# A change to a kernel

A Trainium2 kernel in raw Bass. Each change is traced through the code before it is run; then its result is given, and at the end why.

## The kernel

This version passes the check below.

~~~python
import concourse.bass as bass
from concourse import mybir
from contextlib import ExitStack
F32 = mybir.dt.float32
F32R = mybir.dt.float32r
U32 = mybir.dt.uint32
ALU = mybir.AluOpType
ACT = mybir.ActivationFunctionType
AX_X = mybir.AxisListType.X
P = 128
U_TILES = 3
X_SLOTS = 2
D_SLOTS = 5
D_LAG = 3
A_SLOTS = 4
PAIRS = 8
LOAD = 2 * PAIRS
E_SLOTS = 3
O_SLOTS = 4
AHEAD = 2
POOL_SPLITS = 7
EVEN, ODD = 0, 1
POOL_GATHER = 1040
SLACK = 1000
def plan_units(N, E):
    def first_pair(i):
        return i * (N - 1) - i * (i - 1) // 2
    def on_vector(cols):
        return 70 + 1.04 * cols
    units, loads = [], []
    tensor = vector = scalar = 0.0
    pool = N * 4 * POOL_GATHER
    for k in range(N // 2 - 1, -1, -1):
        tensor = max(tensor, 12e3 + (N - 2 * k) * 4 * POOL_GATHER)
        for at, j in enumerate(range(2 * k + 1, N, PAIRS)):
            for half in range(2):
                for side in (EVEN, ODD):
                    i = 2 * k + side
                    j0 = max(j, i + 1)
                    n = min(j + PAIRS, N) - j0
                    if n <= 0:
                        continue
                    if side == EVEN and at % 2 == 0 and half == 0:
                        width = min(LOAD, N - j) * E
                        loads.append({"k": k, "j": j, "first": len(units)})
                        scalar += 100 + 0.83 * width
                        if k < POOL_SPLITS:
                            pool += 120 + 2.08 * width
                        else:
                            vector += on_vector(width)
                    if at == 0 and half == 0:
                        scalar += 1.5e3 / 2
                        vector += 340 / 2
                    cols = 2 * n * E
                    tensor += cols * (0.84 if side == EVEN else 1.67)
                    vector = max(vector, tensor) + on_vector(cols)
                    if scalar < vector + SLACK:
                        by = "scalar"
                        scalar = max(scalar, vector) + 2 * n * 240
                    elif k < POOL_SPLITS and pool < vector + SLACK:
                        by = "pool"
                        pool = max(pool, vector) + 120 + 1.04 * cols
                        vector += on_vector(cols // 2)
                    else:
                        by = "vector"
                        vector += on_vector(cols)
                    units.append({"k": k, "side": side, "i": i, "j0": j0, "n": n, "half": half, "by": by,
                                  "load": len(loads) - 1, "col": (j0 - loads[-1]["j"]) * E,
                                  "pair": first_pair(i) + j0 - i - 1})
    for w, load in enumerate(loads):
        load["end"] = (loads[w + 1]["first"] if w + 1 < len(loads) else len(units))
    return units, loads
def pairwise_tower_kernel(nc, dense_ctx, ids, tables, param, W_top1, b_top1, W_top2, b_top2, W_top3, out):
    B, N = ids.shape
    E = tables[0].shape[1]
    BB = B // P
    NP = N * (N - 1) // 2
    DC = dense_ctx.shape[1]
    Z = NP + DC
    H1, H2 = W_top2.shape
    G = -(-Z // P)
    M1, M2 = H1 // P, H2 // P
    BANK = 512
    KS = N // 2
    LAST = G - 1
    assert BB == 4 and 2 * E == P and PAIRS * E == BANK and N % 2 == 0
    units, loads = plan_units(N, E)
    NU, NL = len(units), len(loads)
    steps = [[u for u in range(NU) if units[u]["k"] == k] for k in range(KS)]
    def done_by(engine, u):
        names = ("vector", "pool") if engine == "vector" else (engine,)
        return sum(1 for x in units[:u + 1] if x["by"] in names)
    def group_end(g):
        lo, hi = g * P, min((g + 1) * P, NP)
        return max(u for u in range(NU) if units[u]["pair"] < hi and units[u]["pair"] + units[u]["n"] > lo)
    def group_rows(g):
        return min(P, Z - g * P)
    def units_through(k):
        return sum(len(steps[x]) for x in range(k, KS))
    def x_event(k, side):
        return 2 * (KS - 1 - k) + side
    def pool_splits(w):
        return loads[w]["k"] < POOL_SPLITS
    def splits_by(pool, w):
        return sum(1 for x in range(w + 1) if pool_splits(x) == pool)
    def load_width(w):
        return min(LOAD, N - loads[w]["j"]) * E
    def place(k, back):
        return steps[k][max(0, len(steps[k]) - back)]
    split_at = {}
    for w in range(AHEAD, NL):
        first, end = loads[w - AHEAD]["first"], loads[w - AHEAD]["end"]
        split_at.setdefault(("high", first), []).append(w)
        split_at.setdefault(("low", min(first + 3, end - 1)), []).append(w)
    tower_at = {}
    for g in range(LAST, 0, -1):
        tower_at.setdefault(min(group_end(g) + 9, NU - 1), []).append(("group", g))
    for m in range(M1):
        tower_at.setdefault(min(group_end(1) + 12 + 3 * m, NU - 1), []).append(("part", m))
    with ExitStack() as ctx:
        def sb(name, shape, dt=F32):
            return ctx.enter_context(nc.sbuf_tensor(name, shape, dt))
        def ps(name, shape):
            return ctx.enter_context(nc.psum_tensor(name, shape, F32))
        def sem(name):
            return ctx.enter_context(nc.semaphore(name))
        rows_id = sb("rows_id", [P, BB, N], ids.dtype)
        emb = sb("emb", [P, BB, N, E])
        x_parts = sb("x_parts", [P, BB, 2, E], F32R)
        xT_even = sb("xT_even", [P, X_SLOTS, B], F32R)
        xT_odd = sb("xT_odd", [P, X_SLOTS, B])
        w_raw = sb("w_raw", [P, E_SLOTS, LOAD * E])
        w_high = sb("w_high", [P, E_SLOTS, LOAD * E], F32R)
        w_low = sb("w_low", [P, E_SLOTS, LOAD * E], F32R)
        w_odd = sb("w_odd", [P, O_SLOTS, LOAD * E])
        prod_v = sb("prod_v", [P, D_SLOTS, 2 * BANK])
        prod_s = sb("prod_s", [P, A_SLOTS, 2 * BANK])
        z = sb("z", [P, BB, Z])
        zT = sb("zT", [P, G, B])
        w1 = sb("w1", [P, G, H1])
        w2 = sb("w2", [P, M1, H2])
        w3 = sb("w3", [P, M2])
        b1 = sb("b1", [P, M1])
        b2 = sb("b2", [P, M2])
        h1 = sb("h1", [P, M1, B])
        h2 = sb("h2", [P, M2, B])
        yT = sb("yT", [1, B])
        ident = sb("ident", [P, P])
        upsum = [ps(f"upsum{t}", [P, 2, BANK]) for t in range(U_TILES)]
        tpsum = ps("tpsum", [P, B])
        mpsum = ps("mpsum", [P, B])
        ids_in = sem("ids_in")
        weights_in = sem("weights_in")
        dense_in = sem("dense_in")
        gathered = [sem(f"gathered{k}") for k in range(KS)]
        raw_in = [sem(f"raw_in{s}") for s in range(E_SLOTS)]
        odd_in = [sem(f"odd_in{s}") for s in range(O_SLOTS)]
        ident_zero = sem("ident_zero")
        ident_ready = sem("ident_ready")
        zeroed = sem("zeroed")
        high_ready = sem("high_ready")
        low_by_v = sem("low_by_v")
        low_by_p = sem("low_by_p")
        xh_ready = sem("xh_ready")
        xl_ready = sem("xl_ready")
        x_turned = sem("x_turned")
        x_ready = sem("x_ready")
        u_ready = sem("u_ready")
        multiplied = sem("multiplied")
        halved = sem("halved")
        reduced_v = sem("reduced_v")
        reduced_s = sem("reduced_s")
        m_ready = sem("m_ready")
        m_taken = sem("m_taken")
        l1_done = sem("l1_done")
        h1_sum = sem("h1_sum")
        h1_ready = sem("h1_ready")
        l2_done = sem("l2_done")
        h2_ready = sem("h2_ready")
        y_done = sem("y_done")
        y_ready = sem("y_ready")
        stored = sem("stored")
        WEIGHTS = 16 * 6
        def slot(u):
            by = units[u]["by"]
            cols = 2 * units[u]["n"] * E
            if by == "scalar":
                n = done_by("scalar", u) - 1
                return prod_s[:, n % A_SLOTS, 0:cols], n
            n = done_by("vector", u) - 1
            return prod_v[:, n % D_SLOTS, 0:cols], n
        def wait_low(eng, w):
            eng.wait_ge(low_by_p if pool_splits(w) else low_by_v, splits_by(pool_splits(w), w))
        def make_low(eng, w, done):
            eng.wait_ge(high_ready, w + 1)
            s, width = w % E_SLOTS, load_width(w)
            eng.tensor_tensor(w_low[:, s, 0:width], w_raw[:, s, 0:width], w_high[:, s, 0:width].bitcast(F32),
                              ALU.subtract).then_inc(done, 1)
        block = ctx.enter_context(nc.Block())
        @block.sync
        def _(sp):
            sp.dma_start(rows_id[:], ids.rearrange("(c p) f -> p c f", p=P)).then_inc(ids_in, 16)
            def first_pair(i, j):
                return i * (N - 1) - i * (i - 1) // 2 + j - i - 1
            def load(w):
                k, j = loads[w]["k"], loads[w]["j"]
                n = load_width(w) // E
                if w >= E_SLOTS:
                    wait_low(sp, w - E_SLOTS)
                for lo in (0, E):
                    at = first_pair(2 * k, j)
                    sp.dma_start(w_raw[lo:lo + E, w % E_SLOTS, 0:n * E],
                                 param[:, at:at + n, :].rearrange("e q f -> e (q f)")).then_inc(raw_in[w % E_SLOTS], 16)
                if w == 0:
                    sp.wait_ge(zeroed, 2)
                if w >= O_SLOTS:
                    sp.wait_ge(u_ready, loads[w - O_SLOTS]["end"])
                at = first_pair(2 * k + 1, j)
                sp.dma_start(w_odd[E:P, w % O_SLOTS, 0:n * E],
                             param[:, at:at + n, :].rearrange("e q f -> e (q f)")).then_inc(odd_in[w % O_SLOTS], 16)
            for w in range(E_SLOTS):
                load(w)
            sp.dma_start(z[:, :, NP:Z], dense_ctx.rearrange("(c p) d -> p c d", p=P)).then_inc(dense_in, 16)
            sp.dma_start(w1[:, 0:LAST, :], W_top1[0:LAST * P, :].rearrange("(g p) n -> p g n", p=P)).then_inc(weights_in, 16)
            sp.dma_start(w1[0:group_rows(LAST), LAST, :], W_top1[LAST * P:Z, :]).then_inc(weights_in, 16)
            sp.dma_start(w2[:], W_top2.rearrange("(m p) n -> p m n", p=P)).then_inc(weights_in, 16)
            sp.dma_start(w3[:], W_top3).then_inc(weights_in, 16)
            sp.dma_start(b1[:], b_top1).then_inc(weights_in, 16)
            sp.dma_start(b2[:], b_top2).then_inc(weights_in, 16)
            for w in range(E_SLOTS, NL):
                load(w)
            sp.wait_ge(y_ready, 1)
            sp.dma_start(out.rearrange("b o -> o b"), yT[:]).then_inc(stored, 16)
            sp.wait_ge(stored, 16)
        @block.gpsimd
        def _(pool):
            pool.memset(ident[:], 0.0).then_inc(ident_zero, 1)
            pool.wait_ge(ident_zero, 1)
            pool.affine_select(out=ident[:], in_=ident[:], compare_op=ALU.not_equal, fill=1.0, base=0,
                               pattern=[[-1, P]], channel_multiplier=1).then_inc(ident_ready, 1)
            pool.wait_ge(ids_in, 16)
            for k in range(KS - 1, -1, -1):
                for f in (2 * k + 1, 2 * k):
                    for c in range(BB):
                        pool.indirect_dma_start(
                            emb[:, c, f, :], None, tables[f],
                            bass.IndirectOffsetOnAxis(ap=rows_id[:, c, f:f + 1].bitcast(U32), axis=0),
                        ).then_inc(gathered[k], 16)
            for u in range(NU):
                for w in split_at.get(("low", u), []):
                    if pool_splits(w):
                        make_low(pool, w, low_by_p)
                d = units[u]
                if d["by"] == "pool":
                    pool.wait_ge(multiplied, u + 1)
                    p = slot(u)[0].rearrange("p (q h f) -> p q h f", h=2, f=E // 2)
                    pool.tensor_tensor(p[:, :, 0, :], p[:, :, 0, :], p[:, :, 1, :], ALU.add).then_inc(halved, 1)
        @block.tensor
        def _(pe):
            pe.wait_ge(ident_ready, 1)
            results = [0]
            def turn(k, side):
                e = x_event(k, side)
                if e:
                    pe.wait_ge(x_ready, e)
                if side == EVEN:
                    pe.wait_ge(xl_ready, KS - k)
                else:
                    pe.wait_ge(gathered[k], 16 * 2 * BB)
                for c in range(BB):
                    if side == EVEN:
                        src = x_parts[:, c, :, :].rearrange("p h e -> p (h e)").bitcast(F32)
                    else:
                        src = emb[:, c, 2 * k:2 * k + 2, :].rearrange("p f e -> p (f e)")
                    last = pe.transpose(tpsum[:, c * P:(c + 1) * P], src, ident[:])
                last.then_inc(x_turned, 1)
            def take_mpsum():
                if results[0]:
                    pe.wait_ge(m_taken, results[0])
                results[0] += 1
            def turn_group(g):
                u = group_end(g)
                if g == LAST:
                    pe.wait_ge(dense_in, 16)
                pe.wait_ge(reduced_v, done_by("vector", u))
                pe.wait_ge(reduced_s, done_by("scalar", u))
                take_mpsum()
                for c in range(BB):
                    last = pe.transpose(mpsum[0:group_rows(g), c * P:(c + 1) * P],
                                        z[:, c, g * P:g * P + group_rows(g)], ident[:])
                last.then_inc(m_ready, 1)
            def layer1_part(m):
                if m == 0:
                    pe.wait_ge(weights_in, WEIGHTS)
                take_mpsum()
                for g in range(LAST, 0, -1):
                    rows = group_rows(g)
                    last = pe.matmul(mpsum[:], w1[0:rows, g, m * P:(m + 1) * P], zT[0:rows, g, :],
                                     start=(g == LAST), stop=(g == 1))
                last.then_inc(m_ready, 1)
            turn(KS - 1, EVEN)
            turn(KS - 1, ODD)
            for u in range(NU):
                d = units[u]
                k, w = d["k"], d["load"]
                if k > 0 and u == place(k, 6):
                    turn(k - 1, EVEN)
                if k > 0 and u == place(k, 3):
                    turn(k - 1, ODD)
                if u == steps[k][0]:
                    pe.wait_ge(x_ready, x_event(k, ODD) + 1)
                if u == loads[w]["first"]:
                    wait_low(pe, w)
                    pe.wait_ge(odd_in[w % O_SLOTS], 16 * (w // O_SLOTS + 1))
                if u >= U_TILES:
                    pe.wait_ge(multiplied, u - U_TILES + 1)
                cols = slice(d["col"], d["col"] + d["n"] * E)
                for q in range(2):
                    c = 2 * d["half"] + q
                    tile = upsum[u % U_TILES][:, q, 0:d["n"] * E]
                    rows = slice(c * P, (c + 1) * P)
                    if d["side"] == EVEN:
                        pe.matmul(tile, xT_even[:, k % X_SLOTS, rows], w_high[:, w % E_SLOTS, cols], start=True, stop=False)
                        last = pe.matmul(tile, xT_even[:, k % X_SLOTS, rows], w_low[:, w % E_SLOTS, cols],
                                         start=False, stop=True)
                    else:
                        last = pe.matmul(tile, xT_odd[:, k % X_SLOTS, rows], w_odd[:, w % O_SLOTS, cols],
                                         start=True, stop=True)
                last.then_inc(u_ready, 1)
                for what, n in tower_at.get(u, []):
                    turn_group(n) if what == "group" else layer1_part(n)
            turn_group(0)
            pe.wait_ge(m_taken, results[0])
            pe.wait_ge(multiplied, NU)
            for m in range(M1):
                pe.matmul(upsum[m // 2][:, m % 2, :], w1[:, 0, m * P:(m + 1) * P], zT[:, 0, :],
                          start=True, stop=True).then_inc(l1_done, 1)
            for m in range(M1):
                pe.wait_ge(h1_ready, m + 1)
                for n in range(M2):
                    last = pe.matmul(upsum[2][:, n, :], w2[:, m, n * P:(n + 1) * P], h1[:, m, :],
                                     start=(m == 0), stop=(m == M1 - 1))
                    if m == M1 - 1:
                        last.then_inc(l2_done, 1)
            for n in range(M2):
                pe.wait_ge(h2_ready, n + 1)
                last = pe.matmul(mpsum[0:1, :], w3[:, n:n + 1], h2[:, n, :], start=(n == 0), stop=(n == M2 - 1))
            last.then_inc(y_done, 1)
        @block.vector
        def _(dve):
            dve.memset(w_odd[0:E, :, :], 0.0).then_inc(zeroed, 1)
            dve.memset(xT_odd[:], 0.0).then_inc(zeroed, 1)
            pending = []
            def reduce(u):
                d = units[u]
                ring, n = slot(u)
                c = 2 * d["half"]
                into = z[:, c:c + 2, d["pair"]:d["pair"] + d["n"]]
                if d["by"] == "pool":
                    dve.wait_ge(halved, sum(1 for x in units[:u + 1] if x["by"] == "pool"))
                    v = ring.rearrange("p (q h f) -> p q h f", h=2, f=E // 2)[:, :, 0, :]
                    v = v.rearrange("p (c q) f -> p c q f", c=2)
                else:
                    dve.wait_ge(multiplied, u + 1)
                    v = ring.rearrange("p (c q f) -> p c q f", c=2, f=E)
                dve.tensor_reduce(into, v, AX_X, ALU.add).then_inc(reduced_v, 1)
            def x_low(k):
                dve.wait_ge(gathered[k], 16 * 2 * BB)
                dve.wait_ge(xh_ready, KS - k)
                dve.tensor_tensor(x_parts[:, :, 1, :], emb[:, :, 2 * k, :], x_parts[:, :, 0, :].bitcast(F32),
                                  ALU.subtract).then_inc(xl_ready, 1)
            for w in range(AHEAD):
                make_low(dve, w, low_by_v)
            x_low(KS - 1)
            for u in range(NU):
                d = units[u]
                k = d["k"]
                if k > 0 and u == place(k, 8):
                    x_low(k - 1)
                for w in split_at.get(("low", u), []):
                    if not pool_splits(w):
                        make_low(dve, w, low_by_v)
                ring, n = slot(u)
                if d["by"] == "scalar":
                    if n >= A_SLOTS:
                        dve.wait_ge(reduced_s, n - A_SLOTS + 1)
                elif n >= D_SLOTS:
                    dve.wait_ge(reduced_v, n - D_SLOTS + 1)
                dve.wait_ge(u_ready, u + 1)
                c = 2 * d["half"]
                cols = d["n"] * E
                dve.tensor_tensor(ring.rearrange("p (c w) -> p c w", c=2), upsum[u % U_TILES][:, :, 0:cols],
                                  emb[:, c:c + 2, d["j0"]:d["j0"] + d["n"], :].rearrange("p c j f -> p c (j f)"),
                                  ALU.mult).then_inc(multiplied, 1)
                if d["by"] != "scalar":
                    pending.append(u)
                while pending and pending[0] <= u - D_LAG:
                    reduce(pending.pop(0))
            for u in pending:
                reduce(u)
            for m in range(M1):
                dve.wait_ge(l1_done, m + 1)
                if m == 0:
                    dve.wait_ge(m_taken, G + M1)
                dve.tensor_tensor(h1[:, m, :], upsum[m // 2][:, m % 2, :], h1[:, m, :], ALU.add).then_inc(h1_sum, 1)
        @block.scalar
        def _(act):
            taken = [0]
            def make_high(w):
                s, width = w % E_SLOTS, load_width(w)
                act.wait_ge(raw_in[s], 32 * (w // E_SLOTS + 1))
                if w >= E_SLOTS:
                    act.wait_ge(u_ready, loads[w - E_SLOTS]["end"])
                act.activation(w_high[:, s, 0:width], w_raw[:, s, 0:width], ACT.Copy).then_inc(high_ready, 1)
            def x_high(k):
                act.wait_ge(gathered[k], 16 * 2 * BB)
                if k < KS - 1:
                    act.wait_ge(x_turned, x_event(k + 1, EVEN) + 1)
                act.activation(x_parts[:, :, 0, :], emb[:, :, 2 * k, :], ACT.Copy).then_inc(xh_ready, 1)
            def copy_x(k, side):
                act.wait_ge(x_turned, x_event(k, side) + 1)
                if k + X_SLOTS < KS:
                    act.wait_ge(u_ready, units_through(k + X_SLOTS))
                if side == EVEN:
                    act.activation(xT_even[:, k % X_SLOTS, :], tpsum[:], ACT.Copy).then_inc(x_ready, 1)
                else:
                    act.activation(xT_odd[E:P, k % X_SLOTS, :], tpsum[E:P, :], ACT.Copy).then_inc(x_ready, 1)
            def copy_group(g):
                taken[0] += 1
                act.wait_ge(m_ready, taken[0])
                rows = group_rows(g)
                act.activation(zT[0:rows, g, :], mpsum[0:rows, :], ACT.Copy).then_inc(m_taken, 1)
            def copy_part(m):
                taken[0] += 1
                act.wait_ge(m_ready, taken[0])
                if m == 0:
                    act.wait_ge(weights_in, WEIGHTS)
                act.activation(h1[:, m, :], mpsum[:], ACT.Identity, bias=b1[:, m:m + 1]).then_inc(m_taken, 1)
            def reduce(u):
                d = units[u]
                ring = slot(u)[0]
                act.wait_ge(multiplied, u + 1)
                for r in range(2):
                    for q in range(d["n"]):
                        at = (r * d["n"] + q) * E
                        last = act.activation(ring[:, at:at + E], ring[:, at:at + E], ACT.Copy,
                                              accum_out=z[:, 2 * d["half"] + r, d["pair"] + q:d["pair"] + q + 1])
                last.then_inc(reduced_s, 1)
            for w in range(AHEAD):
                make_high(w)
            act.wait_ge(zeroed, 2)
            x_high(KS - 1)
            copy_x(KS - 1, EVEN)
            copy_x(KS - 1, ODD)
            for u in range(NU):
                k = units[u]["k"]
                if k > 0 and u == place(k, 8):
                    x_high(k - 1)
                for w in split_at.get(("high", u), []):
                    make_high(w)
                if k > 0 and u == place(k, 6):
                    copy_x(k - 1, EVEN)
                if k > 0 and u == place(k, 3):
                    copy_x(k - 1, ODD)
                if units[u]["by"] == "scalar":
                    reduce(u)
                for what, n in tower_at.get(u, []):
                    copy_group(n) if what == "group" else copy_part(n)
            copy_group(0)
            for m in range(M1):
                act.wait_ge(h1_sum, m + 1)
                act.activation(h1[:, m, :], h1[:, m, :], ACT.Relu).then_inc(h1_ready, 1)
            for n in range(M2):
                act.wait_ge(l2_done, n + 1)
                act.activation(h2[:, n, :], upsum[2][:, n, :], ACT.Relu, bias=b2[:, n:n + 1]).then_inc(h2_ready, 1)
            act.wait_ge(y_done, 1)
            act.activation(yT[:], mpsum[0:1, :], ACT.Copy).then_inc(y_ready, 1)
def kernel(**inputs):
    import numpy as np
    import concourse.bacc as bacc
    from concourse.bass_utils import run_bass_kernel_spmd
    nc = bacc.Bacc("TRN2", target_bir_lowering=False, num_devices=1)
    arrays = {}
    def give(name, a):
        a = np.ascontiguousarray(a)
        arrays[name] = a
        return nc.dram_tensor(name, a.shape, mybir.dt.from_np(a.dtype), kind="ExternalInput").ap()
    named = {n: give(n, inputs[n]) for n in ("dense_ctx", "ids", "W_top1", "W_top2")}
    for n in ("b_top1", "b_top2", "W_top3"):
        named[n] = give(n, np.asarray(inputs[n]).reshape(-1, P).T)
    n_fields = inputs["ids"].shape[1]
    tables = [give(f"tbl_{f}", inputs[f"tbl_{f}"]) for f in range(n_fields)]
    param = give("param", np.asarray(inputs["L0_rec_param"]).transpose(2, 1, 0))
    out = nc.dram_tensor("out", (inputs["ids"].shape[0], 1), F32, kind="ExternalOutput").ap()
    pairwise_tower_kernel(nc, tables=tables, param=param, out=out, **named)
    r = run_bass_kernel_spmd(nc, [arrays], core_ids=[0])
    return r.results[0]["out"]
~~~

## The check

Each version is built for the chip and then run in the instruction-level simulator with its race detector on. The run must end, and the outputs must be finite and agree with the reference within bounds. A version can fail by a data race, a semaphore race, a deadlock, NaN or inf, wrong values, a read of memory that it has not written, or a refusal by the build. The simulator fills memory that was never written with NaN and refuses most reads of bytes that still belong to an earlier tile. The race detector takes semaphore waits and drains, with what follows from them, as order. Queue order serves between TensorE's matmuls and transposes, except in the row-tile case below; on another engine it does not order a compute instruction's write after an earlier compute instruction's read, whatever the distance. It also counts as data races, when nothing orders them, two engines on one PSUM bank and 32-partition quadrant, reads included; two matmuls from different row tiles of one tiling mode into one bank and quadrant; and two Pool instructions in which different Q7 cores both read or both write the same 16 partitions, the cores being counted from each operand's start partition. A wait on an engine's compute instruction covers its earlier compute instructions. Most reads of SBUF or PSUM bytes last written under another tensor's name are refused, padding included.

## Change 1, to the kernel above

~~~diff
--- before.py
+++ after.py
@@ -9,66 +9,60 @@
 AX_X = mybir.AxisListType.X
 P = 128
 U_TILES = 3
-X_SLOTS = 2
+X_SLOTS = 3
 D_SLOTS = 5
 D_LAG = 3
 A_SLOTS = 4
 PAIRS = 8
 LOAD = 2 * PAIRS
-E_SLOTS = 3
-O_SLOTS = 4
-AHEAD = 2
-POOL_SPLITS = 7
-EVEN, ODD = 0, 1
+W_SLOTS = 4
+AHEAD = 3
+POOL_SPLITS = 16
+LATE_PLACES = 24
+XH_BACK, XL_BACK, TURN_BACK = 12, 9, 7
 POOL_GATHER = 1040
 SLACK = 1000
-def plan_units(N, E):
-    def first_pair(i):
-        return i * (N - 1) - i * (i - 1) // 2
+POOL_AT = 1.0
+def plan_units(N, E, BB):
     def on_vector(cols):
         return 70 + 1.04 * cols
     units, loads = [], []
     tensor = vector = scalar = 0.0
-    pool = N * 4 * POOL_GATHER
-    for k in range(N // 2 - 1, -1, -1):
-        tensor = max(tensor, 12e3 + (N - 2 * k) * 4 * POOL_GATHER)
-        for at, j in enumerate(range(2 * k + 1, N, PAIRS)):
-            for half in range(2):
-                for side in (EVEN, ODD):
-                    i = 2 * k + side
-                    j0 = max(j, i + 1)
-                    n = min(j + PAIRS, N) - j0
-                    if n <= 0:
-                        continue
-                    if side == EVEN and at % 2 == 0 and half == 0:
-                        width = min(LOAD, N - j) * E
-                        loads.append({"k": k, "j": j, "first": len(units)})
-                        scalar += 100 + 0.83 * width
-                        if k < POOL_SPLITS:
-                            pool += 120 + 2.08 * width
-                        else:
-                            vector += on_vector(width)
-                    if at == 0 and half == 0:
-                        scalar += 1.5e3 / 2
-                        vector += 340 / 2
-                    cols = 2 * n * E
-                    tensor += cols * (0.84 if side == EVEN else 1.67)
-                    vector = max(vector, tensor) + on_vector(cols)
-                    if scalar < vector + SLACK:
-                        by = "scalar"
-                        scalar = max(scalar, vector) + 2 * n * 240
-                    elif k < POOL_SPLITS and pool < vector + SLACK:
-                        by = "pool"
-                        pool = max(pool, vector) + 120 + 1.04 * cols
-                        vector += on_vector(cols // 2)
-                    else:
-                        by = "vector"
-                        vector += on_vector(cols)
-                    units.append({"k": k, "side": side, "i": i, "j0": j0, "n": n, "half": half, "by": by,
-                                  "load": len(loads) - 1, "col": (j0 - loads[-1]["j"]) * E,
-                                  "pair": first_pair(i) + j0 - i - 1})
+    pool = N * BB * POOL_GATHER * POOL_AT
+    for i in range(N - 2, -1, -1):
+        tensor = max(tensor, 12e3 + (N - i) * BB * POOL_GATHER)
+        scalar += 800
+        vector += 340
+        for j in range(i + 1, N, PAIRS):
+            n = min(PAIRS, N - j)
+            if (j - i - 1) % LOAD == 0:
+                width = min(LOAD, N - j) * E
+                loads.append({"i": i, "j": j, "first": len(units), "width": width})
+                scalar += 100 + 0.83 * width
+                if i < POOL_SPLITS:
+                    pool += 120 + 2.08 * width
+                else:
+                    vector += on_vector(width)
+            blocks = BB if 2 * n <= PAIRS else BB // 2
+            for c0 in range(0, BB, blocks):
+                cols = blocks * n * E
+                tensor += 0.84 * cols
+                vector = max(vector, tensor) + on_vector(cols)
+                if scalar < vector + SLACK:
+                    by = "scalar"
+                    scalar = max(scalar, vector) + blocks * n * 240
+                elif i < POOL_SPLITS and pool < vector + SLACK:
+                    by = "pool"
+                    pool = max(pool, vector) + 120 + 1.04 * cols
+                    vector += on_vector(cols // 2)
+                else:
+                    by = "vector"
+                    vector += on_vector(cols)
+                units.append({"i": i, "j0": j, "n": n, "c0": c0, "blocks": blocks, "by": by,
+                              "load": len(loads) - 1, "col": (j - loads[-1]["j"]) * E,
+                              "pair": i * (N - 1) - i * (i - 1) // 2 + j - i - 1})
     for w, load in enumerate(loads):
-        load["end"] = (loads[w + 1]["first"] if w + 1 < len(loads) else len(units))
+        load["end"] = loads[w + 1]["first"] if w + 1 < len(loads) else len(units)
     return units, loads
 def pairwise_tower_kernel(nc, dense_ctx, ids, tables, param, W_top1, b_top1, W_top2, b_top2, W_top3, out):
     B, N = ids.shape
@@ -81,12 +75,13 @@
     G = -(-Z // P)
     M1, M2 = H1 // P, H2 // P
     BANK = 512
-    KS = N // 2
+    FIRST = N - 2
     LAST = G - 1
-    assert BB == 4 and 2 * E == P and PAIRS * E == BANK and N % 2 == 0
-    units, loads = plan_units(N, E)
+    STAGES = [(LAST, 3), (2, 1)]
+    assert BB == 4 and 2 * E == P and PAIRS * E == BANK
+    units, loads = plan_units(N, E, BB)
     NU, NL = len(units), len(loads)
-    steps = [[u for u in range(NU) if units[u]["k"] == k] for k in range(KS)]
+    begins = [min(u for u in range(NU) if units[u]["i"] == i) for i in range(N - 1)]
     def done_by(engine, u):
         names = ("vector", "pool") if engine == "vector" else (engine,)
         return sum(1 for x in units[:u + 1] if x["by"] in names)
@@ -95,28 +90,41 @@
         return max(u for u in range(NU) if units[u]["pair"] < hi and units[u]["pair"] + units[u]["n"] > lo)
     def group_rows(g):
         return min(P, Z - g * P)
-    def units_through(k):
-        return sum(len(steps[x]) for x in range(k, KS))
-    def x_event(k, side):
-        return 2 * (KS - 1 - k) + side
+    def units_through(i):
+        return begins[i - 1] if i else NU
     def pool_splits(w):
-        return loads[w]["k"] < POOL_SPLITS
+        return loads[w]["i"] < POOL_SPLITS
     def splits_by(pool, w):
         return sum(1 for x in range(w + 1) if pool_splits(x) == pool)
-    def load_width(w):
-        return min(LOAD, N - loads[w]["j"]) * E
-    def place(k, back):
-        return steps[k][max(0, len(steps[k]) - back)]
+    def preparations(back):
+        at, unit = {}, 0
+        for i in range(FIRST - 1, -1, -1):
+            early = (back + 3) // 4 if i > LATE_PLACES else back
+            unit = max(unit, begins[i] - early, begins[i + 2] if i + 2 <= FIRST else 0)
+            at.setdefault(unit, []).append(i)
+        return at
+    high_at, low_at, turn_at = preparations(XH_BACK), preparations(XL_BACK), preparations(TURN_BACK)
     split_at = {}
     for w in range(AHEAD, NL):
         first, end = loads[w - AHEAD]["first"], loads[w - AHEAD]["end"]
         split_at.setdefault(("high", first), []).append(w)
-        split_at.setdefault(("low", min(first + 3, end - 1)), []).append(w)
+        split_at.setdefault(("low", min(first + 1, end - 1)), []).append(w)
     tower_at = {}
-    for g in range(LAST, 0, -1):
-        tower_at.setdefault(min(group_end(g) + 9, NU - 1), []).append(("group", g))
-    for m in range(M1):
-        tower_at.setdefault(min(group_end(1) + 12 + 3 * m, NU - 1), []).append(("part", m))
+    free = 0
+    for g in range(LAST, -1, -1):
+        if g > 0:
+            free = max(free, min(group_end(g) + 9, NU - 1))
+            tower_at.setdefault(free, []).append(("group", g, 0))
+            free += 1
+        for first, last in STAGES:
+            if g == last:
+                for m in range(M1):
+                    for x in range(first, last - 1, -1):
+                        free = min(free + 1, NU - 1)
+                        tower_at.setdefault(free, []).append(("product", m, x))
+                    tower_at.setdefault(free, []).append(("part", m, first))
+                free += 1
+    free = min(free, NU - 1)
     with ExitStack() as ctx:
         def sb(name, shape, dt=F32):
             return ctx.enter_context(nc.sbuf_tensor(name, shape, dt))
@@ -126,13 +134,11 @@
             return ctx.enter_context(nc.semaphore(name))
         rows_id = sb("rows_id", [P, BB, N], ids.dtype)
         emb = sb("emb", [P, BB, N, E])
-        x_parts = sb("x_parts", [P, BB, 2, E], F32R)
-        xT_even = sb("xT_even", [P, X_SLOTS, B], F32R)
-        xT_odd = sb("xT_odd", [P, X_SLOTS, B])
-        w_raw = sb("w_raw", [P, E_SLOTS, LOAD * E])
-        w_high = sb("w_high", [P, E_SLOTS, LOAD * E], F32R)
-        w_low = sb("w_low", [P, E_SLOTS, LOAD * E], F32R)
-        w_odd = sb("w_odd", [P, O_SLOTS, LOAD * E])
+        x_parts = sb("x_parts", [P, 2, BB, 2, E], F32R)
+        xT = sb("xT", [P, X_SLOTS, B], F32R)
+        w_raw = sb("w_raw", [P, W_SLOTS, LOAD * E])
+        w_high = sb("w_high", [P, W_SLOTS, LOAD * E], F32R)
+        w_low = sb("w_low", [P, W_SLOTS, LOAD * E], F32R)
         prod_v = sb("prod_v", [P, D_SLOTS, 2 * BANK])
         prod_s = sb("prod_s", [P, A_SLOTS, 2 * BANK])
         z = sb("z", [P, BB, Z])
@@ -152,12 +158,10 @@
         ids_in = sem("ids_in")
         weights_in = sem("weights_in")
         dense_in = sem("dense_in")
-        gathered = [sem(f"gathered{k}") for k in range(KS)]
-        raw_in = [sem(f"raw_in{s}") for s in range(E_SLOTS)]
-        odd_in = [sem(f"odd_in{s}") for s in range(O_SLOTS)]
+        gathered = [sem(f"gathered{f}") for f in range(N)]
+        raw_in = [sem(f"raw_in{s}") for s in range(W_SLOTS)]
         ident_zero = sem("ident_zero")
         ident_ready = sem("ident_ready")
-        zeroed = sem("zeroed")
         high_ready = sem("high_ready")
         low_by_v = sem("low_by_v")
         low_by_p = sem("low_by_p")
@@ -183,42 +187,35 @@
         WEIGHTS = 16 * 6
         def slot(u):
             by = units[u]["by"]
-            cols = 2 * units[u]["n"] * E
+            cols = units[u]["blocks"] * units[u]["n"] * E
             if by == "scalar":
                 n = done_by("scalar", u) - 1
                 return prod_s[:, n % A_SLOTS, 0:cols], n
             n = done_by("vector", u) - 1
             return prod_v[:, n % D_SLOTS, 0:cols], n
+        def u_tile(u):
+            return upsum[u % U_TILES][:].rearrange("p q w -> p (q w)").rearrange("p (c w) -> p c w", c=units[u]["blocks"])
         def wait_low(eng, w):
             eng.wait_ge(low_by_p if pool_splits(w) else low_by_v, splits_by(pool_splits(w), w))
         def make_low(eng, w, done):
             eng.wait_ge(high_ready, w + 1)
-            s, width = w % E_SLOTS, load_width(w)
+            s, width = w % W_SLOTS, loads[w]["width"]
             eng.tensor_tensor(w_low[:, s, 0:width], w_raw[:, s, 0:width], w_high[:, s, 0:width].bitcast(F32),
                               ALU.subtract).then_inc(done, 1)
         block = ctx.enter_context(nc.Block())
         @block.sync
         def _(sp):
             sp.dma_start(rows_id[:], ids.rearrange("(c p) f -> p c f", p=P)).then_inc(ids_in, 16)
-            def first_pair(i, j):
-                return i * (N - 1) - i * (i - 1) // 2 + j - i - 1
             def load(w):
-                k, j = loads[w]["k"], loads[w]["j"]
-                n = load_width(w) // E
-                if w >= E_SLOTS:
-                    wait_low(sp, w - E_SLOTS)
+                i, j, s = loads[w]["i"], loads[w]["j"], w % W_SLOTS
+                n = loads[w]["width"] // E
+                at = i * (N - 1) - i * (i - 1) // 2 + j - i - 1
+                if w >= W_SLOTS:
+                    wait_low(sp, w - W_SLOTS)
                 for lo in (0, E):
-                    at = first_pair(2 * k, j)
-                    sp.dma_start(w_raw[lo:lo + E, w % E_SLOTS, 0:n * E],
-                                 param[:, at:at + n, :].rearrange("e q f -> e (q f)")).then_inc(raw_in[w % E_SLOTS], 16)
-                if w == 0:
-                    sp.wait_ge(zeroed, 2)
-                if w >= O_SLOTS:
-                    sp.wait_ge(u_ready, loads[w - O_SLOTS]["end"])
-                at = first_pair(2 * k + 1, j)
-                sp.dma_start(w_odd[E:P, w % O_SLOTS, 0:n * E],
-                             param[:, at:at + n, :].rearrange("e q f -> e (q f)")).then_inc(odd_in[w % O_SLOTS], 16)
-            for w in range(E_SLOTS):
+                    sp.dma_start(w_raw[lo:lo + E, s, 0:n * E],
+                                 param[:, at:at + n, :].rearrange("e q f -> e (q f)")).then_inc(raw_in[s], 16)
+            for w in range(W_SLOTS):
                 load(w)
             sp.dma_start(z[:, :, NP:Z], dense_ctx.rearrange("(c p) d -> p c d", p=P)).then_inc(dense_in, 16)
             sp.dma_start(w1[:, 0:LAST, :], W_top1[0:LAST * P, :].rearrange("(g p) n -> p g n", p=P)).then_inc(weights_in, 16)
@@ -227,7 +224,7 @@
             sp.dma_start(w3[:], W_top3).then_inc(weights_in, 16)
             sp.dma_start(b1[:], b_top1).then_inc(weights_in, 16)
             sp.dma_start(b2[:], b_top2).then_inc(weights_in, 16)
-            for w in range(E_SLOTS, NL):
+            for w in range(W_SLOTS, NL):
                 load(w)
             sp.wait_ge(y_ready, 1)
             sp.dma_start(out.rearrange("b o -> o b"), yT[:]).then_inc(stored, 16)
@@ -239,13 +236,12 @@
             pool.affine_select(out=ident[:], in_=ident[:], compare_op=ALU.not_equal, fill=1.0, base=0,
                                pattern=[[-1, P]], channel_multiplier=1).then_inc(ident_ready, 1)
             pool.wait_ge(ids_in, 16)
-            for k in range(KS - 1, -1, -1):
-                for f in (2 * k + 1, 2 * k):
-                    for c in range(BB):
-                        pool.indirect_dma_start(
-                            emb[:, c, f, :], None, tables[f],
-                            bass.IndirectOffsetOnAxis(ap=rows_id[:, c, f:f + 1].bitcast(U32), axis=0),
-                        ).then_inc(gathered[k], 16)
+            for f in range(N - 1, -1, -1):
+                for c in range(BB):
+                    pool.indirect_dma_start(
+                        emb[:, c, f, :], None, tables[f],
+                        bass.IndirectOffsetOnAxis(ap=rows_id[:, c, f:f + 1].bitcast(U32), axis=0),
+                    ).then_inc(gathered[f], 16)
             for u in range(NU):
                 for w in split_at.get(("low", u), []):
                     if pool_splits(w):
@@ -259,20 +255,13 @@
         def _(pe):
             pe.wait_ge(ident_ready, 1)
             results = [0]
-            def turn(k, side):
-                e = x_event(k, side)
-                if e:
-                    pe.wait_ge(x_ready, e)
-                if side == EVEN:
-                    pe.wait_ge(xl_ready, KS - k)
-                else:
-                    pe.wait_ge(gathered[k], 16 * 2 * BB)
+            def turn(i):
+                pe.wait_ge(xl_ready, FIRST - i + 1)
+                if i < FIRST:
+                    pe.wait_ge(x_ready, FIRST - i)
                 for c in range(BB):
-                    if side == EVEN:
-                        src = x_parts[:, c, :, :].rearrange("p h e -> p (h e)").bitcast(F32)
-                    else:
-                        src = emb[:, c, 2 * k:2 * k + 2, :].rearrange("p f e -> p (f e)")
-                    last = pe.transpose(tpsum[:, c * P:(c + 1) * P], src, ident[:])
+                    last = pe.transpose(tpsum[:, c * P:(c + 1) * P],
+                                        x_parts[:, i % 2, c, :, :].rearrange("p h e -> p (h e)").bitcast(F32), ident[:])
                 last.then_inc(x_turned, 1)
             def take_mpsum():
                 if results[0]:
@@ -289,46 +278,41 @@
                     last = pe.transpose(mpsum[0:group_rows(g), c * P:(c + 1) * P],
                                         z[:, c, g * P:g * P + group_rows(g)], ident[:])
                 last.then_inc(m_ready, 1)
-            def layer1_part(m):
-                if m == 0:
+            def layer1_product(m, g):
+                first, last_g = [x for x in STAGES if x[0] >= g >= x[1]][0]
+                if g == first:
                     pe.wait_ge(weights_in, WEIGHTS)
-                take_mpsum()
-                for g in range(LAST, 0, -1):
-                    rows = group_rows(g)
-                    last = pe.matmul(mpsum[:], w1[0:rows, g, m * P:(m + 1) * P], zT[0:rows, g, :],
-                                     start=(g == LAST), stop=(g == 1))
-                last.then_inc(m_ready, 1)
-            turn(KS - 1, EVEN)
-            turn(KS - 1, ODD)
+                    take_mpsum()
+                rows = group_rows(g)
+                last = pe.matmul(mpsum[:], w1[0:rows, g, m * P:(m + 1) * P], zT[0:rows, g, :],
+                                 start=(g == first), stop=(g == last_g))
+                if g == last_g:
+                    last.then_inc(m_ready, 1)
+            turn(FIRST)
             for u in range(NU):
                 d = units[u]
-                k, w = d["k"], d["load"]
-                if k > 0 and u == place(k, 6):
-                    turn(k - 1, EVEN)
-                if k > 0 and u == place(k, 3):
-                    turn(k - 1, ODD)
-                if u == steps[k][0]:
-                    pe.wait_ge(x_ready, x_event(k, ODD) + 1)
+                i, w = d["i"], d["load"]
+                for x in turn_at.get(u, []):
+                    turn(x)
+                if u == begins[i]:
+                    pe.wait_ge(x_ready, FIRST - i + 1)
                 if u == loads[w]["first"]:
                     wait_low(pe, w)
-                    pe.wait_ge(odd_in[w % O_SLOTS], 16 * (w // O_SLOTS + 1))
                 if u >= U_TILES:
                     pe.wait_ge(multiplied, u - U_TILES + 1)
                 cols = slice(d["col"], d["col"] + d["n"] * E)
-                for q in range(2):
-                    c = 2 * d["half"] + q
-                    tile = upsum[u % U_TILES][:, q, 0:d["n"] * E]
-                    rows = slice(c * P, (c + 1) * P)
-                    if d["side"] == EVEN:
-                        pe.matmul(tile, xT_even[:, k % X_SLOTS, rows], w_high[:, w % E_SLOTS, cols], start=True, stop=False)
-                        last = pe.matmul(tile, xT_even[:, k % X_SLOTS, rows], w_low[:, w % E_SLOTS, cols],
-                                         start=False, stop=True)
-                    else:
-                        last = pe.matmul(tile, xT_odd[:, k % X_SLOTS, rows], w_odd[:, w % O_SLOTS, cols],
-                                         start=True, stop=True)
+                tiles = u_tile(u)
+                for q in range(d["blocks"]):
+                    tile = tiles[:, q, 0:d["n"] * E]
+                    x = xT[:, i % X_SLOTS, (d["c0"] + q) * P:(d["c0"] + q + 1) * P]
+                    pe.matmul(tile, x, w_high[:, w % W_SLOTS, cols], start=True, stop=False)
+                    last = pe.matmul(tile, x, w_low[:, w % W_SLOTS, cols], start=False, stop=True)
                 last.then_inc(u_ready, 1)
-                for what, n in tower_at.get(u, []):
-                    turn_group(n) if what == "group" else layer1_part(n)
+                for what, n, g in tower_at.get(u, []):
+                    if what == "group":
+                        turn_group(n)
+                    if what == "product":
+                        layer1_product(n, g)
             turn_group(0)
             pe.wait_ge(m_taken, results[0])
             pe.wait_ge(multiplied, NU)
@@ -348,35 +332,34 @@
             last.then_inc(y_done, 1)
         @block.vector
         def _(dve):
-            dve.memset(w_odd[0:E, :, :], 0.0).then_inc(zeroed, 1)
-            dve.memset(xT_odd[:], 0.0).then_inc(zeroed, 1)
             pending = []
             def reduce(u):
                 d = units[u]
                 ring, n = slot(u)
-                c = 2 * d["half"]
-                into = z[:, c:c + 2, d["pair"]:d["pair"] + d["n"]]
+                c, blocks = d["c0"], d["blocks"]
+                into = z[:, c:c + blocks, d["pair"]:d["pair"] + d["n"]]
                 if d["by"] == "pool":
                     dve.wait_ge(halved, sum(1 for x in units[:u + 1] if x["by"] == "pool"))
                     v = ring.rearrange("p (q h f) -> p q h f", h=2, f=E // 2)[:, :, 0, :]
-                    v = v.rearrange("p (c q) f -> p c q f", c=2)
+                    v = v.rearrange("p (c q) f -> p c q f", c=blocks)
                 else:
                     dve.wait_ge(multiplied, u + 1)
-                    v = ring.rearrange("p (c q f) -> p c q f", c=2, f=E)
+                    v = ring.rearrange("p (c q f) -> p c q f", c=blocks, f=E)
                 dve.tensor_reduce(into, v, AX_X, ALU.add).then_inc(reduced_v, 1)
-            def x_low(k):
-                dve.wait_ge(gathered[k], 16 * 2 * BB)
-                dve.wait_ge(xh_ready, KS - k)
-                dve.tensor_tensor(x_parts[:, :, 1, :], emb[:, :, 2 * k, :], x_parts[:, :, 0, :].bitcast(F32),
+            def x_low(i):
+                dve.wait_ge(gathered[i], 16 * BB)
+                dve.wait_ge(xh_ready, FIRST - i + 1)
+                p = x_parts[:, i % 2, :, :, :]
+                dve.tensor_tensor(p[:, :, 1, :], emb[:, :, i, :], p[:, :, 0, :].bitcast(F32),
                                   ALU.subtract).then_inc(xl_ready, 1)
             for w in range(AHEAD):
                 make_low(dve, w, low_by_v)
-            x_low(KS - 1)
+            dve.wait_ge(gathered[N - 1], 16 * BB)
+            x_low(FIRST)
             for u in range(NU):
                 d = units[u]
-                k = d["k"]
-                if k > 0 and u == place(k, 8):
-                    x_low(k - 1)
+                for x in low_at.get(u, []):
+                    x_low(x)
                 for w in split_at.get(("low", u), []):
                     if not pool_splits(w):
                         make_low(dve, w, low_by_v)
@@ -387,44 +370,45 @@
                 elif n >= D_SLOTS:
                     dve.wait_ge(reduced_v, n - D_SLOTS + 1)
                 dve.wait_ge(u_ready, u + 1)
-                c = 2 * d["half"]
+                c, blocks = d["c0"], d["blocks"]
                 cols = d["n"] * E
-                dve.tensor_tensor(ring.rearrange("p (c w) -> p c w", c=2), upsum[u % U_TILES][:, :, 0:cols],
-                                  emb[:, c:c + 2, d["j0"]:d["j0"] + d["n"], :].rearrange("p c j f -> p c (j f)"),
+                dve.tensor_tensor(ring.rearrange("p (c w) -> p c w", c=blocks), u_tile(u)[:, :, 0:cols],
+                                  emb[:, c:c + blocks, d["j0"]:d["j0"] + d["n"], :].rearrange("p c j f -> p c (j f)"),
                                   ALU.mult).then_inc(multiplied, 1)
                 if d["by"] != "scalar":
                     pending.append(u)
                 while pending and pending[0] <= u - D_LAG:
                     reduce(pending.pop(0))
+                for what, m, g in tower_at.get(u, []):
+                    if what == "part" and g != LAST:
+                        dve.wait_ge(m_ready, LAST + M1 + m + 1)
+                        dve.tensor_tensor(h1[:, m, :], mpsum[:], h1[:, m, :], ALU.add).then_inc(m_taken, 1)
             for u in pending:
                 reduce(u)
             for m in range(M1):
                 dve.wait_ge(l1_done, m + 1)
                 if m == 0:
-                    dve.wait_ge(m_taken, G + M1)
+                    dve.wait_ge(m_taken, LAST + 2 * M1)
                 dve.tensor_tensor(h1[:, m, :], upsum[m // 2][:, m % 2, :], h1[:, m, :], ALU.add).then_inc(h1_sum, 1)
         @block.scalar
         def _(act):
             taken = [0]
             def make_high(w):
-                s, width = w % E_SLOTS, load_width(w)
-                act.wait_ge(raw_in[s], 32 * (w // E_SLOTS + 1))
-                if w >= E_SLOTS:
-                    act.wait_ge(u_ready, loads[w - E_SLOTS]["end"])
+                s, width = w % W_SLOTS, loads[w]["width"]
+                act.wait_ge(raw_in[s], 32 * (w // W_SLOTS + 1))
+                if w >= W_SLOTS:
+                    act.wait_ge(u_ready, loads[w - W_SLOTS]["end"])
                 act.activation(w_high[:, s, 0:width], w_raw[:, s, 0:width], ACT.Copy).then_inc(high_ready, 1)
-            def x_high(k):
-                act.wait_ge(gathered[k], 16 * 2 * BB)
-                if k < KS - 1:
-                    act.wait_ge(x_turned, x_event(k + 1, EVEN) + 1)
-                act.activation(x_parts[:, :, 0, :], emb[:, :, 2 * k, :], ACT.Copy).then_inc(xh_ready, 1)
-            def copy_x(k, side):
-                act.wait_ge(x_turned, x_event(k, side) + 1)
-                if k + X_SLOTS < KS:
-                    act.wait_ge(u_ready, units_through(k + X_SLOTS))
-                if side == EVEN:
-                    act.activation(xT_even[:, k % X_SLOTS, :], tpsum[:], ACT.Copy).then_inc(x_ready, 1)
-                else:
-                    act.activation(xT_odd[E:P, k % X_SLOTS, :], tpsum[E:P, :], ACT.Copy).then_inc(x_ready, 1)
+            def x_high(i):
+                act.wait_ge(gathered[i], 16 * BB)
+                if i + 2 <= FIRST:
+                    act.wait_ge(x_turned, FIRST - i - 1)
+                act.activation(x_parts[:, i % 2, :, 0, :], emb[:, :, i, :], ACT.Copy).then_inc(xh_ready, 1)
+            def copy_x(i):
+                act.wait_ge(x_turned, FIRST - i + 1)
+                if i + X_SLOTS <= FIRST:
+                    act.wait_ge(u_ready, units_through(i + X_SLOTS))
+                act.activation(xT[:, i % X_SLOTS, :], tpsum[:], ACT.Copy).then_inc(x_ready, 1)
             def copy_group(g):
                 taken[0] += 1
                 act.wait_ge(m_ready, taken[0])
@@ -440,32 +424,32 @@
                 d = units[u]
                 ring = slot(u)[0]
                 act.wait_ge(multiplied, u + 1)
-                for r in range(2):
+                for r in range(d["blocks"]):
                     for q in range(d["n"]):
                         at = (r * d["n"] + q) * E
                         last = act.activation(ring[:, at:at + E], ring[:, at:at + E], ACT.Copy,
-                                              accum_out=z[:, 2 * d["half"] + r, d["pair"] + q:d["pair"] + q + 1])
+                                              accum_out=z[:, d["c0"] + r, d["pair"] + q:d["pair"] + q + 1])
                 last.then_inc(reduced_s, 1)
             for w in range(AHEAD):
                 make_high(w)
-            act.wait_ge(zeroed, 2)
-            x_high(KS - 1)
-            copy_x(KS - 1, EVEN)
-            copy_x(KS - 1, ODD)
+            x_high(FIRST)
+            copy_x(FIRST)
             for u in range(NU):
-                k = units[u]["k"]
-                if k > 0 and u == place(k, 8):
-                    x_high(k - 1)
+                for x in high_at.get(u, []):
+                    x_high(x)
                 for w in split_at.get(("high", u), []):
                     make_high(w)
-                if k > 0 and u == place(k, 6):
-                    copy_x(k - 1, EVEN)
-                if k > 0 and u == place(k, 3):
-                    copy_x(k - 1, ODD)
+                for x in turn_at.get(u, []):
+                    copy_x(x)
                 if units[u]["by"] == "scalar":
                     reduce(u)
-                for what, n in tower_at.get(u, []):
-                    copy_group(n) if what == "group" else copy_part(n)
+                for what, n, g in tower_at.get(u, []):
+                    if what == "group":
+                        copy_group(n)
+                    if what == "part" and g == LAST:
+                        copy_part(n)
+                    if what == "part" and g != LAST:
+                        taken[0] += 1
             copy_group(0)
             for m in range(M1):
                 act.wait_ge(h1_sum, m + 1)
~~~

### Trace

1. Hunks in order.
- Constants: X_SLOTS 3, W_SLOTS 4 for the raw, high and low rings, AHEAD 3, Pool splits for i < 16, placement distances 12/9/7.
- Planner: units go per field i, with `blocks` 4 or 2 instead of halves; each i opens its own loads.
- Helpers: `begins`, `preparations`, a staged `tower_at`.
- Buffers: x_parts doubled, one xT with three slots, w_odd and xT_odd gone, `gathered` per field, `zeroed` and `odd_in` gone.
- `u_tile` views the upsum pair as 2x512 or 4x256.
- SP loads: both halves only. Pool: gathers per field.
- PE: `turn(i)`, `layer1_product`, F32R matmuls for every i.
- DVE: x_low, the product and reduce by blocks, a new add from mpsum into h1.
- ACT: x_high, copy_x, staged parts.

2. Space. E = 64 and B = 512 follow from the assertion. x_parts goes 2 to 4 KiB, xT 8 to 6, the three w rings 36 to 48, w_odd 16 to 0. The sum falls by 4 KiB. PSUM stays 3x2 + 1 + 1 = 8 banks. Semaphores grow by about N/2.

3. Units. For i = N-2, n = 1, so blocks = 4 and there is one unit; n up to 4 gives 4x4x64 = 1024 columns, and n = 8 gives 2x8x64 = 1024. Both fit the 1024-wide rings. With blocks = 4 the tile stride is 256 and n*E ≤ 256, so no matmul crosses a bank.
Two blocks share a bank, each with `start=True`. Does the second start harm the first? The first has already had its `stop=True` matmul; the Trainium skill (PSUM) says a first matmul clears bits and not data, and nothing more accumulates in block 0. Its values stand.

4. Weight ring. `load(w)` for w ≥ 4 waits for the low split of w-4, which itself waited `high_ready`, so both readers of w_raw are finished. `make_high(w)` waits `u_ready >= loads[w-4]["end"]`: PE has read w_high and w_low of that slot, and PE had waited for low w-4. `make_low(w)` waits `high_ready >= w+1` and inherits that order, across the change from DVE to Pool too. `raw_in[s]` rises 32 per use and is fully waited before the next use. Loads 0..2 are split on DVE with low_by_v; they have i near N-2, which the counts put on DVE for N of 20 or more. Closed.

5. x_parts slot i%2. x_high(i) waits `x_turned >= FIRST - i - 1`; turn(i+2) is the increment numbered FIRST-(i+2)+1 = FIRST-i-1. Exact. x_low(i) follows x_high(i) by xh_ready. turn(i) waits xl_ready FIRST-i+1 and, for tpsum, x_ready FIRST-i, which is copy_x(i+1).
xT slot i%3 was last used by i+3. copy_x waits `units_through(i+3)` = begins[i+2], meaning every unit of i+3 and above. Exact.
All 128 partitions of xT are written by the copy, so losing the memset leaves nothing unwritten.

6. Does placement deadlock? First trips: begins for FIRST, FIRST-1, FIRST-2, FIRST-3 are 0, 1, 2, 3. With early values 3, 3, 2 for large i, unit 0 holds high, low and turn of FIRST-1 and FIRST-2.
ACT: x_high(F-1) with no turn wait, x_high(F-2) waiting x_turned ≥ 1 (turn(FIRST), before the loop), make_high(3), copy_x(F-1), copy_x(F-2). PE: turn(F-1), then turn(F-2) waiting x_ready 2 from copy_x(F-1). DVE: both x_low. This proceeds.
In general, high_at(i) ≥ begins[i+2], and turn_at(i+2) is strictly below begins[i+2]. Hence copy_x(i+2) already precedes x_high(i) in ACT's queue, and its turn wait is already met. For copy_x(i), the unit is at least begins[i+2], so the awaited matmuls stand before turn(i) on PE. High ≤ low ≤ turn because the distances 12, 9, 7 (or 3, 3, 2) shrink. No cycle appears.

7. Splits: w goes in at the first unit of load w-3 on ACT, and low at first+1 or end-1. PE needs it only at the first unit of w, later by two loads. make_high there waits for the end of load w-4, which is the first unit of load w-3, so only earlier PE units are required. The queues advance.

8. Fields. A product of i reads emb fields i+1 and up. DVE waits `gathered[N - 1]` explicitly, then gathered[i] in each x_low in descending order, ahead of the units. Each semaphore gets four DMAs, 64, and the wait is 16*BB = 64. ACT waits for its own field. Closed.

9. Rings prod_v and prod_s: the slot waits are unchanged and count by done_by. The pooled view splits (q h f) over blocks*n pairs, then (c q) by blocks; shapes match z[:, c:c+blocks, n]. ACT's accum column uses c0 + r. z is covered once per pair and block.

10. Tower. Order of m_ready: groups LAST..3 (LAST-2), M1 parts, groups 2 and 1, M1 parts, group 0. DVE's wait `LAST + M1 + m + 1` is the part m of stage two. ACT bumps `taken` for these, so copy_group(0) awaits LAST+2*M1+1, correct.
m_taken is now incremented by ACT and DVE. Can the increments swap? Each follows an m_ready which PE gives only after `take_mpsum` saw the previous m_taken, so they form one chain. The same chain puts ACT's copy_part(m) before DVE's add to h1, and every zT copy of a stage before its first product.
DVE's end wait LAST+2*M1 omits group 0, but `l1_done` comes after PE's full m_taken wait; no loss.
The DVE add has one PSUM input, fp32, legal. Bank mpsum is held by one engine at a time.

11. DVE blocked at a part on unit u: PE must finish its tower at u. It needs multiplied u-2, x_low and splits placed at or before u, and ACT's copies up to u; reduce(u) on ACT needs only product u, already issued. turn_group needs reductions at least nine units back, while DVE lags three. This runs on.

12. Could tower entries fall at unit NU and be lost? `free += 1` is unclamped before a group. N is not printed; taking N = 40 as an illustration, group 1 ends in i = 3, about 30 units before the end, so it sits near NU-22 and eight products end near NU-13 for M1 = 4. Stage one also fits between groups 3 and 2 (9 + 16 units in about 32). STAGES also needs LAST ≥ 3. The sizes are not printed; a mismatch there would hang or give wrong values.

13. Numerics: the odd fields now use the same high/low split as the even ones: (xh+xl) times wh, then wl. The accuracy of the even side carries over.

14. Weighing: no certain fault was found. The riskiest new access is DVE's in-place add of mpsum into h1, closed by `dve.wait_ge(m_ready, LAST + M1 + m + 1)` together with PE's take_mpsum. The remaining doubt is the unseen sizes in the tower placement. The version is expected to pass.

Verdict before the run: it passes the check (chance of passing: 84 in 100).

### Result

The version passed the check.

## Why change 1 passed

A near version deadlocked:

~~~text
DeadlockException: Deadlock detected!
simulate(): machine quiescent with 31 timeline(s) still parked — deadlock:
  core 0 I-114: parked on SemWait { wait: SyncWait { sync_type: semaphore, id: 150, ant_name: Some("low_by_v"), wait_mode: sem_ge_imm, wait_value: Some(16), wait_reg: None }, receive_overhead_ns: 0 }
  core 0 I-1244: parked on SemWait { wait: SyncWait { sync_type: semaphore, id: 153, ant_name: Some("xl_ready"), wait_mode: sem_ge_imm, wait_value: Some(15), wait_reg: None }, receive_overhead_ns: 12 }
[cut]
~~~

From that version to this one:

~~~diff
--- before.py
+++ after.py
@@ -97,9 +97,12 @@
     def splits_by(pool, w):
         return sum(1 for x in range(w + 1) if pool_splits(x) == pool)
-    def prepared_at(u, back):
-        def at(i):
+    def preparations(back):
+        at, unit = {}, 0
+        for i in range(FIRST - 1, -1, -1):
             early = (back + 3) // 4 if i > LATE_PLACES else back
-            return max(begins[i] - early, begins[i + 2] if i + 2 <= FIRST else 0)
-        return [i for i in range(FIRST - 1, -1, -1) if at(i) == u]
+            unit = max(unit, begins[i] - early, begins[i + 2] if i + 2 <= FIRST else 0)
+            at.setdefault(unit, []).append(i)
+        return at
+    high_at, low_at, turn_at = preparations(XH_BACK), preparations(XL_BACK), preparations(TURN_BACK)
     split_at = {}
     for w in range(AHEAD, NL):
@@ -290,5 +293,5 @@
                 d = units[u]
                 i, w = d["i"], d["load"]
-                for x in prepared_at(u, TURN_BACK):
+                for x in turn_at.get(u, []):
                     turn(x)
                 if u == begins[i]:
@@ -356,5 +359,5 @@
             for u in range(NU):
                 d = units[u]
-                for x in prepared_at(u, XL_BACK):
+                for x in low_at.get(u, []):
                     x_low(x)
                 for w in split_at.get(("low", u), []):
@@ -433,9 +436,9 @@
             copy_x(FIRST)
             for u in range(NU):
-                for x in prepared_at(u, XH_BACK):
+                for x in high_at.get(u, []):
                     x_high(x)
                 for w in split_at.get(("high", u), []):
                     make_high(w)
-                for x in prepared_at(u, TURN_BACK):
+                for x in turn_at.get(u, []):
                     copy_x(x)
                 if units[u]["by"] == "scalar":
~~~

The easiest place to break is the order of fields at `LATE_PLACES`, where `early` jumps. The waits on `xh_ready`, `xl_ready`, `x_turned` and `x_ready` count fields in descending order: `turn(i)` needs `xl_ready` FIRST - i + 1 and `x_ready` FIRST - i. That rule comes from the code, and so do the placements.

The near version placed each field alone, without `max(unit, ...)`. The parked value 15 on `xl_ready`, which only PE awaits, fits field 24 with FIRST = 38, so N = 40 (inferred, not printed). Let begins[25] be b. Fields 25 and 26 have four units each, so begins[24] is b+4 and begins[26] is b-4. For turns, 25 lands at b-2 and 24 at max(b-3, b-4) = b-3. For high and low, 25 lands at b-3 and 24 at b-4. Field 24 precedes 25 everywhere.

Then `turn(24)` needs `x_ready` 14 when only the 13 copies of fields 38 to 26 have been made. Next on ACT is `copy_x(24)`, which waits for `x_turned` 15 and so for `turn(24)` itself, and `copy_x(25)` stands behind it. This cycle alone never resolves. The message shows PE stopped sooner, at `xl_ready`, so DVE had not finished both `x_low(24)` and `x_low(25)`. The likely reason is that `x_low(24)` at b-4 needs `xh_ready` 15, hence `x_high(25)` at b-3: if unit b-4 is reduced on ACT, that reduction stands before `x_high(25)` and awaits the product that stands behind `x_low(24)` on DVE. The `low_by_v` wait is likely SP's, a consequence.

Here the running `unit` puts both turns at b-2 and both splits at b-3, 25 first.

On a chip. No chip run of this version is shown, and a pass in the simulator leaves that open.

The trace in hindsight. Step 6 is the one that meets this fault: it showed that `copy_x(i+2)` precedes `x_high(i)` and that high, low and turn keep their order for one field. It did not name the running `unit`, nor trace the jump of `early` at `LATE_PLACES`, where neighbouring fields could swap; that is the one real risk left unargued. Steps 5 and 10 recount correctly: FIRST - i - 1 turns, and LAST + M1 + m + 1 results.

Step 12 rested on a guess of N = 40, and its figures NU-22, NU-13 and 32 units hold for that value. The pass settles its doubt about the tower placement for the tested sizes.

To carry over. When work items are placed by a per-item distance but their semaphores count them in a fixed order, check that the placement stays monotone where the distance changes, by computing the two items on either side of that threshold.
